# A change to a kernel

A Trainium2 kernel in raw Bass. Each change is traced through the code before it is run; then its result is given, and at the end why.

## The inputs

From the reference program:

~~~python
kernel_name = 'mk_decoder_postln_d2_seqx_r8_49f7e9'
~~~

The reference program's inputs, by name, type and shape:

~~~text
x: float32 [8, 56, 256]
ctx_2048: float32 [8, 1500, 256]
mask_BxS2_ik0: int32 [8, 1500]
L0_attn_Wq: float32 [256, 2048]
L0_attn_bq: float32 [2048]
L0_attn_Wk: float32 [256, 2048]
L0_attn_bk: float32 [2048]
L0_attn_Wv: float32 [256, 2048]
L0_attn_bv: float32 [2048]
L0_attn_Wo: float32 [2048, 256]
L0_attn_bo: float32 [256]
L0_xattn_Wq: float32 [256, 256]
L0_xattn_bq: float32 [256]
L0_xattn_Wkv: float32 [256, 512]
L0_xattn_bkv: float32 [512]
L0_xattn_Wp: float32 [256, 256]
L0_xattn_bp: float32 [256]
L0_ffn_w1: float32 [256, 256]
L0_ffn_w3: float32 [256, 256]
L0_ffn_w2: float32 [256, 256]
L0_ffn_wr: float32 [8, 256]
L1_attn_Wq: float32 [256, 256]
L1_attn_bq: float32 [256]
L1_attn_Wk: float32 [256, 256]
L1_attn_bk: float32 [256]
L1_attn_Wv: float32 [256, 256]
L1_attn_bv: float32 [256]
L1_attn_Wo: float32 [256, 256]
L1_attn_bo: float32 [256]
L1_xattn_Wq: float32 [256, 256]
L1_xattn_bq: float32 [256]
L1_xattn_Wk: float32 [256, 256]
L1_xattn_bk: float32 [256]
L1_xattn_Wv: float32 [256, 256]
L1_xattn_bv: float32 [256]
L1_xattn_Wo: float32 [256, 256]
L1_xattn_bo: float32 [256]
L1_xattn_ln_gamma: float32 [256]
L1_xattn_ln_beta: float32 [256]
L1_xattn_residual_scale: float32 []
L1_ffn_gate_weight: float32 [8, 256]
L1_ffn_gate_up_weights: float32 [8, 352, 256]
L1_ffn_down_weights: float32 [8, 256, 176]
L1_ffn_shared_gate_up: float32 [704, 256]
L1_ffn_shared_down: float32 [256, 352]
~~~

## The kernel

This version passes the check below. Parts that the changes do not touch are left out, as marked.

~~~python
from contextlib import ExitStack
import numpy as np
import concourse.bass as bass
from concourse import mybir
from concourse.alu_op_type import AluOpType as ALU
F32 = mybir.dt.float32
BF16 = mybir.dt.bfloat16
F16 = mybir.dt.float16
I16 = mybir.dt.int16
I32 = mybir.dt.int32
U32 = mybir.dt.uint32
ACT = mybir.ActivationFunctionType
# ... lines 13 to 19 left out
KP = 125
KT = KEYS // KP
H = 16
HD = D // H
DH0 = 128
EPS = 1e-5
LN255 = float(np.log(255.0))
MASKED = -1e30
E, F, FS = 8, 176, 352
UNIT = 2 * KP
V_STEP = 2
UNITS = KEYS // UNIT
PAIRS = H // 2
BLOCK = 500
BLOCKS = KEYS // BLOCK
TILES_PER_BLOCK = BLOCK // KP
LAG = 2
PRODUCT_LAG = 2
CUTS = 7
CHUNKS = 4
CHUNK = KEYS // CHUNKS
CHUNK_LOADS = 6
SPLIT_SCALE = 16.0
UNSCALE = 1.0 / (SPLIT_SCALE * SPLIT_SCALE)
ROUND_AT = 1024.0
K_PARTS = (0, 1, None, 0)
Q_PARTS = (0, 0, None, 1)
MAX_ROW = 32
# ... lines 48 to 66 stand in the diff
    done = [before]
    def link(instruction):
        done[0] += 1
        instruction.then_inc(sem, 1)
        engine.wait_ge(sem, done[0])
    return link
def bcast(ap, shape):
    return ap.broadcast_to(shape)
NORM_SEMS = "var_ready std_ready x_ready xT_psum xT_ready"
def norm_vector(nc, dve, link, k, s, y):
    link(nc.vector.tensor_tensor(k.sum[:], y, k.res[:], ALU.add))
    for t in range(TT):
        last = nc.vector.bn_stats(k.stats[:, t, :], k.sum[:, t, :])
    link(last)
    for t in range(TT):
        last = nc.vector.bn_aggr(k.mv[:, t, :], k.stats[:, t, :])
    last.then_inc(s["var_ready"], 1)
    dve.wait_ge(s["std_ready"], 1)
    link(nc.vector.reciprocal(k.rstd[:], k.std[:]))
    for t in range(TT):
        last = nc.vector.tensor_scalar(k.x_tok[:, t, :], k.sum[:, t, :], k.mv[:, t, 0:1],
                                       k.rstd[:, t:t + 1], ALU.subtract, ALU.mult)
    last.then_inc(s["x_ready"], 1)
def norm_scalar(nc, act, k, s, xT_psum):
    act.wait_ge(s["var_ready"], 1)
    nc.scalar.activation(k.std[:], k.mv[:, :, 1], ACT.Sqrt, bias=EPS).then_inc(s["std_ready"], 1)
    act.wait_ge(s["xT_psum"], 1)
    nc.scalar.activation(k.x_T[:], xT_psum, ACT.Copy).then_inc(s["xT_ready"], 1)
# ... lines 95 to 103 left out
ATT_SEMS = ("s_ready t_link shifted exp_done p_ready pT_ready pT_sbuf o_ready o_sbuf")
GROUPS = TT * H // 4
def attention_tensor(nc, pe, k, s, score_operands, value_product, sc, pt, o):
    for g in range(GROUPS + 3):
        if g < GROUPS:
            p, heads = g // 4, range(4 * (g % 4), 4 * (g % 4) + 4)
            if g >= 2:
                pe.wait_ge(s["shifted"], g - 1)
            for j, h in enumerate(heads):
# ... lines 113 to 134 left out
def attention_vector(nc, dve, k, s, add_term, sc):
# ... lines 136 to 140 left out
    for g in range(GROUPS + 1):
        if g < GROUPS:
# ... lines 143 to 148 left out
            nc.vector.tensor_reduce(k.row[:, g % 2, 0:4], k.shift[:, g % 2], AX.X, ALU.max, negate=True)\
                .then_inc(s["shifted"], 1)
# ... lines 151 to 159 left out
def attention_scalar(nc, act, k, s, pt, o, place_output):
    for g in range(GROUPS + 3):
        if g < GROUPS:
            act.wait_ge(s["shifted"], g + 1)
# ... lines 164 to 181 left out
def attention_buffers(nc, ctx, k):
    buffer = lambda name: ctx.enter_context(nc.sbuf_tensor(f"{name}_{k.phase}", [TP, 2, 4, TP], F32))
    k.shift, k.expo, k.prob, k.probT = buffer("shift"), buffer("expo"), buffer("prob"), buffer("probT")
    k.row = ctx.enter_context(nc.sbuf_tensor(f"row_{k.phase}", [TP, 2, 12], F32))
def layer0_attention(nc, k, d):
    k.phase = "a0"
    with ExitStack() as ctx:
# ... lines 189 to 204 left out
        s = k.sems("a0", "kv_w kv_bias kv_split kv_rows x wqk0 wqk1 wqk2 wqk3 wv wo bias qk_ready q_evac k_evac v_ready v_evac idm mask res y q_pair "
                   + ATT_SEMS + " " + NORM_SEMS)
        y = ps[0:TP, 6:8, :].rearrange("p b (t n) -> p (b t) n", n=D)
        sc, pt, o = [ps[:, i, :] for i in (0, 1)], [ps[:, i, :] for i in (2, 3)], [ps[:, i, :] for i in (4, 5)]
        with nc.Block() as block:
            @block.sync
            def _(sp):
                sp.dma_start(k.x_T[:], d["x_T"].rearrange("(c p) n -> p c n", p=128)).then_inc(s["x"], 16)
                for i in range(4):
                    of = slice(i * 4 * DH0, (i + 1) * 4 * DH0)
                    for n, name in enumerate(("a0_Wq", "a0_Wk")):
                        sp.dma_start(w[:, n, :, of], d[name].rearrange("(c p) n -> p c n", p=128)[:, :, of])\
                            .then_inc(s[f"wqk{i}"], 16)
                sp.dma_start(w[:, 2], d["a0_Wv"].rearrange("(c p) n -> p c n", p=128)).then_inc(s["wv"], 16)
                sp.dma_start(wo[:], d["a0_Wo"].rearrange("(h p) n -> p h n", p=128)).then_inc(s["wo"], 16)
                sp.dma_start(kv_bias, d["c0_bkv"]).then_inc(s["kv_bias"], 16)
                sp.dma_start(k.kv_w, d["c0_Wkv"].rearrange("(c p) n -> p c n", p=128)).then_inc(s["kv_w"], 16)
                sp.wait_ge(s["kv_split"], 6)
                for i in range(3):
                    sp.dma_start(k.kv_bias_rows[i:i + 1, :], bias_parts[0:1, i, :]).then_inc(s["kv_rows"], 16)
                sp.wait_ge(s["kv_w"], 16)
                sp.wait_ge(s["kv_rows"], 48)
            @block.gpsimd
            def _(pool):
# ... lines 229 to 258 left out
            @block.tensor
            def _(pe):
# ... lines 261 to 303 left out
            @block.scalar
            def _(act):
                act.dma_start(bqk[:], d["a0_bqk"]).then_inc(s["bias"], 16)
                act.dma_start(bv[:], d["a0_bv"].partition_broadcast(TP)).then_inc(s["bias"], 16)
                act.dma_start(bo[:], d["a0_bo"].partition_broadcast(TP)).then_inc(s["bias"], 16)
                act.dma_start(k.x_tok[:], d["x"].rearrange("(t p) n -> p t n", p=TP)).then_inc(s["bias"], 16)
                act.wait_ge(s["bias"], 64)
                for h in range(H):
                    act.wait_ge(s["qk_ready"], 2 * h + 1)
                    nc.scalar.activation(q_T[:, :, h], ps[:, 2 * (h % 2), 0:TOKENS], ACT.Identity,
                                         bias=bqk[:, 0, h:h + 1]).then_inc(s["q_evac"], 1)
                def place_output(g, bank):
                    h = 4 * (g % 4)
                    return nc.scalar.activation(
                        o_T[:, h:h + 4, (g // 4) * TP:(g // 4 + 1) * TP],
                        bank[:, 0:4 * TP].rearrange("p (j t) -> p j t", j=4), ACT.Copy)
                attention_scalar(nc, act, k, s, pt, o, place_output)
                norm_scalar(nc, act, k, s, ps[:, 0:2, 0:TOKENS])
            @block.vector
            def _(dve):
                link = linker(dve, s["res"])
                dve.wait_ge(s["bias"], 64)
                link(nc.vector.tensor_tensor(k.res[:], k.x_tok[:],
                                             bcast(bo[:].unsqueeze(1), [TP, TT, D]), ALU.add))
                for h in range(H):
                    dve.wait_ge(s["qk_ready"], 2 * h + 2)
                    nc.vector.tensor_scalar(k_T[:, h, :], ps[:, 2 * (h % 2) + 1, 0:TOKENS],
                                            bqk[:, 1, h:h + 1], None, ALU.add).then_inc(s["k_evac"], 1)
                for i in range(TT * 4):
                    t, n = i // 4, i % 4
                    dve.wait_ge(s["v_ready"], i + 1)
                    nc.vector.tensor_tensor(v[:, t, n * 512:(n + 1) * 512], ps[0:TP, 4 + i % 2, :],
                                            bv[:, n * 512:(n + 1) * 512], ALU.add).then_inc(s["v_evac"], 1)
                dve.wait_ge(s["mask"], 1)
                def add_term(g, out, scores):
                    return nc.vector.scalar_tensor_tensor(
                        out, scores[0:TP, 0:4 * TP].rearrange("p (j t) -> p j t", j=4), float(1.0 / np.sqrt(DH0)),
                        bcast(mask[:].unsqueeze(1), [TP, 4, TP]), ALU.mult, ALU.add)
                attention_vector(nc, dve, k, s, add_term, sc)
                dve.wait_ge(s["y"], 1)
                norm_vector(nc, dve, link, k, s, y)
def load_keys(sp, k, pair, chunk):
    at = slice(chunk * CHUNK, (chunk + 1) * CHUNK)
    for side in range(2):
        h = 2 * pair + side
        for j, part in enumerate(K_PARTS):
# ... lines 350 to 358 left out
ORDER = (("score", 0), ("score", 1), ("pair", 0), ("product", 0), ("one", 0), ("pair", 2), ("score", 2), ("score", 3),
         ("mixed", 0), ("product", 1), ("one", 1))
# ... lines 361 to 372 left out
def steps(T):
    scoring, again = T < PAIRS * BLOCKS, 0 <= second(T) < PAIRS * BLOCKS
    sides = side_halves(T)
    for what, i in ORDER:
        if what in ("pair", "one", "mixed") and scoring or what in ("score", "product") and again:
# ... lines 378 to 380 left out
        for _ in range(SIDE_EACH):
# ... lines 382 to 385 left out
def ring_places():
    at, n = {}, 0
    for T in range(TIMES):
        for what, i in steps(T):
            if what in ("pair", "one", "mixed"):
# ... lines 391 to 397 left out
def layer0_cross_attention(nc, k, d):
    with ExitStack() as ctx:
# ... lines 400 to 463 left out
        cs = k.sems("b0", "ones ones_row l0 l1 l2 kv k_max v_unit v_seen v_read k_scale k_inv k_int k_float k_back hi lo kT "
                   "placed stored vlink vzero v_reduced v_scale v_inv v_times v_int v_steps "
                   "q_load q q_link q_halves q_turned q_out q_stored")
        s = k.sems("c0", "side_w side_l0 side_l1 side_l2 k_given k_taken k_st0 k_st1 k_st2 v_given v_taken v_st0 v_st1 side_ones qx qx_zero q_mixed kx_ones w const "
                   "given taken rows link scored2 exp rounded vlink pv pv_sb tail ctx ctxT ctxT_sb y "
                   + NORM_SEMS)
# ... lines 470 to 497 left out
        def wait_unit(engine, sem, r, u, lag=0, per_unit=1):
            if isinstance(r, int) and r * IN_LOOP + u < lag:
                return
            engine.wait_ge(sem, per_unit * (r * IN_LOOP + (u - lag + 1)))
        with nc.Block() as block:
            @block.sync
            def _(sp):
# ... lines 505 to 538 left out
                def load_queries():
                    sp.wait_ge(cs["q_stored"], 16)
                    for side in range(2):
                        for j, part in enumerate(Q_PARTS):
# ... lines 543 to 610 left out
            @block.gpsimd
            def _(pool):
# ... lines 613 to 629 left out
                    behind(scale_back, r, 0, 1)
                    behind(low, r, 0, 1)
                rounds(pool, step, flush)
                for i in range(4):
                    pool.wait_ge(s["const"], i + 1)
                    of = slice((i % 2) * wide, (i % 2 + 1) * wide)
                    nc.gpsimd.affine_select(out=fold[:, of], in_=fold[:, of], compare_op=ALU.not_equal, fill=1.0,
                                            base=-32 * i, pattern=[[-1, wide]], channel_multiplier=1)\
                        .then_inc(s["const"], 1)
                pool.wait_ge(s["const"], 5)
                pool.wait_ge(cs["v_seen"], UNITS)
                nc.gpsimd.partition_all_reduce(v_reduced, v_max, KP, bass.bass_isa.ReduceOp.absmax)\
                    .then_inc(cs["v_reduced"], 1)
                pool.wait_ge(cs["v_inv"], 1)
                link = linker(pool, s["vlink"])
                def sum_values(group):
                    pool.wait_ge(cs["v_steps"], 8 * group + 8)
                    if group == 0:
                        pool.wait_ge(cs["stored"], (UNITS // 2) * 32)
                    tiles = v_steps[:, 16 * group:16 * group + 16, :].rearrange("p (j a) n -> p j a n", a=2)
                    link(nc.gpsimd.tensor_tensor(v_sums[:, group], tiles[:, 0], tiles[:, 1], ALU.add))
                    for j in range(2, 8):
                        link(nc.gpsimd.tensor_tensor(v_sums[:, group], v_sums[:, group], tiles[:, j], ALU.add))
                for i in range(KT // V_STEP):
                    at = v_rows[:, i * V_STEP:(i + 1) * V_STEP, :]
                    nc.gpsimd.tensor_tensor(at, at, bcast(v_inv.unsqueeze(1), [KP, V_STEP, D]), ALU.mult)\
                        .then_inc(cs["v_times"], 1)
# ... lines 657 to 662 stand in the diff
                                            ALU.add, ALU.mult).then_inc(s["rounded"], 1)
            @block.tensor
            def _(pe):
                pe.wait_ge(cs["ones"], 1)
                def project(r, u):
                    pe.wait_ge(loaded[u % 3], r * 32 + (u // 3 + 1) * 16)
                    wait_unit(pe, cs["k_int"], r, u, 3)
                    wait_unit(pe, cs["v_read"], r, u, 3)
                    for kv in range(2):
                        of = slice(kv * D, (kv + 1) * D)
                        bank = ps[0:KP, 2 * (u % 3) + kv, :]
                        nc.tensor.matmul(bank.rearrange("p (j n) -> p j n", j=2), ones[:],
                                         bcast(bias_rows[:, of].unsqueeze(1), [KP, 2, D]),
                                         start=True, stop=False, skip_group_check=True)
                        for j in range(2):
                            for c in range(C2):
                                last = nc.tensor.matmul(bank[:, j * D:(j + 1) * D],
                                                        rows[:, u % 3, c, j * KP:(j + 1) * KP],
                                                        kv_w[:, c, of], start=False, stop=(c == C2 - 1),
                                                        skip_group_check=True)
                    last.then_inc(cs["kv"], 1)
                def turn(r, u):
                    wait_unit(pe, cs["lo"], r, u)
                    wait_unit(pe, cs["placed"], r, u, 2)
                    for i in range(2):
                        for c in range(C2):
                            for j in range(2):
# ... lines 690 to 739 left out
                def mixed(T):
                    pair, at = divmod(T, BLOCKS)
                    n = place["mixed", T, 0]
# ... lines 743 to 786 left out
                def score(n):
# ... lines 788 to 790 left out
                    if n >= 2:
                        pe.wait_ge(s["exp"], n - 1)
# ... lines 793 to 838 left out
                for T in range(TIMES):
# ... lines 840 to 847 left out
                    for what, i in steps(T):
# ... lines 849 to 852 left out
                        elif what == "mixed":
                            mixed(T)
# ... lines 855 to 879 left out
            @block.vector
            def _(dve):
# ... lines 882 to 954 left out
                def last_maximum(pair):
                    T = (pair + 1) * BLOCKS - 1
                    return max(place["mixed", T, 0], place["one", T, 1])
# ... lines 958 to 1021 left out
                for T in range(TIMES):
# ... lines 1023 to 1026 left out
                    for what, i in steps(T):
# ... lines 1028 to 1032 left out
                        elif what == "mixed":
                            highest(place["mixed", T, 0], pair, 3, at)
# ... lines 1035 to 1040 left out
                        if at == 0 and T > 0 and what in ("pair", "one", "mixed"):
                            if cut == 0:
                                dve.wait_ge(s["taken"], last_maximum(pair - 1) + 1)
                            for _ in range(2 if what == "pair" else 1):
# ... lines 1045 to 1067 left out
            @block.scalar
            def _(act):
# ... lines 1070 to 1140 left out
                for n in range(PAIRS * KT):
# ... lines 1142 to 1144 left out
                    nc.scalar.activation(expo[:, n % SLOTS], ps[0:KP, 4 + 2 * (n % 2):6 + 2 * (n % 2), 0:TOKENS],
                                         ACT.Exp, scale=UNSCALE, bias=LN255).then_inc(s["exp"], 1)
# ... lines 1147 to 1152 left out
def route_shift(nc, link, k, logits, shifted):
    r = k.route
    link(nc.vector.tensor_reduce(r[:, :, 24], logits, AX.X, ALU.max, negate=True))
    nc.vector.tensor_tensor(r[:, :, 0:8], logits, bcast(r[:, :, 24:25], [TP, TT, E]), ALU.add)\
        .then_inc(shifted, 1)
def route_choose(nc, link, k, gates, normalise, chosen):
# ... lines 1159 to 1161 left out
    link(nc.vector.tensor_tensor(r[:, :, 0:8], r[:, :, 8:16], bcast(r[:, :, 26:27], [TP, TT, E]), ALU.mult))
    for t in range(TT):
        last = nc.vector.max(r[:, t, 16:24], r[:, t, 0:8])
    link(last)
    for t in range(TT):
        last = nc.vector.max_index(k.route_at[:, t, :], r[:, t, 16:24], r[:, t, 0:8])
    link(last)
    link(nc.vector.tensor_copy(k.route_idx[:], k.route_at[:]))
    if normalise:
        link(nc.vector.tensor_tensor(r[:, :, 27], r[:, :, 16], r[:, :, 17], ALU.add))
        link(nc.vector.reciprocal(r[:, :, 28], r[:, :, 27]))
        link(nc.vector.tensor_tensor(r[:, :, 16:18], r[:, :, 16:18], bcast(r[:, :, 28:29], [TP, TT, 2]),
                                     ALU.mult))
    for i in range(2):
        to = (r[:, :, 8:16], gates)[i]
        link(nc.vector.tensor_tensor(r[:, :, 29:37], bcast(k.expert[:].unsqueeze(1), [TP, TT, E]),
                                     bcast(k.route_idx[:, :, i:i + 1], [TP, TT, E]), ALU.is_equal))
        link(nc.vector.tensor_tensor(to, r[:, :, 29:37], bcast(r[:, :, 16 + i:17 + i], [TP, TT, E]), ALU.mult))
    nc.vector.tensor_tensor(gates, gates, r[:, :, 8:16], ALU.add).then_inc(chosen, 1)
def layer0_mlp(nc, k, d):
    with ExitStack() as ctx:
        sb = lambda n, sh, dt=F32: ctx.enter_context(nc.sbuf_tensor(n, sh, dt))
        w = sb("f0_w", [128, 3, C2, D])
        wr = sb("f0_wr", [128, C2, E])
        h1 = sb("f0_h1", [128, C2, TOKENS])
        h2 = sb("f0_h2", [TP, TT, D])
        gates = sb("f0_gates", [TP, TT, E])
# ... lines 1189 to 1203 stand in the diff
            def _(pool):
                nc.gpsimd.iota(k.expert_i[:], pattern=[[1, E]], base=0, channel_multiplier=0)\
                    .then_inc(s["iota"], 1)
                pool.wait_ge(s["iota"], 1)
# ... lines 1208 to 1225 stand in the diff
                                                start=(c == 0), stop=(c == C2 - 1))
                last.then_inc(s["h2"], 1)
                pe.wait_ge(s["h2_sb"], 1)
                pe.wait_ge(s["gates"], 1)
                for c in range(C2):
                    for t in range(TT):
                        last = nc.tensor.matmul(ps[:, 5, c * E:(c + 1) * E], h2[:, t, c * 128:(c + 1) * 128],
# ... lines 1233 to 1238 stand in the diff
                last.then_inc(s["y"], 1)
                norm_tensor(nc, pe, k, s, ps[:, 1:3, 0:TOKENS])
            @block.scalar
            def _(act):
                act.wait_ge(s["shifted"], 1)
                nc.scalar.activation(k.route[:, :, 8:16], k.route[:, :, 0:8], ACT.Exp).then_inc(s["exp"], 1)
                act.wait_ge(s["h1"], 1)
                nc.scalar.activation(h1[:], ps[:, 1:3, 0:TOKENS], ACT.Silu).then_inc(s["h1_sb"], 1)
                act.wait_ge(s["h2"], 1)
                nc.scalar.activation(h2[:], h2_ps, ACT.Silu).then_inc(s["h2_sb"], 1)
                norm_scalar(nc, act, k, s, ps[:, 1:3, 0:TOKENS])
            @block.vector
            def _(dve):
                link = linker(dve, s["link"])
                link(nc.vector.memset(y_sb[:], 0.0))
                link(nc.vector.tensor_copy(k.res[:], k.x_tok[:]))
                dve.wait_ge(s["logits"], 1)
                dve.wait_ge(s["iota"], 2)
                route_shift(nc, link, k, logits, s["shifted"])
                dve.wait_ge(s["exp"], 1)
                route_choose(nc, link, k, gates[:], True, s["gates"])
                dve.wait_ge(s["mixed"], 1)
                nc.vector.tensor_copy(mixed[:], ps[:, 5, 0:C2 * E].rearrange("p (c e) -> p c e", e=E))\
                    .then_inc(s["mixed_sb"], 1)
                dve.wait_ge(s["y"], 1)
                link(nc.vector.tensor_copy(y_sb[0:E, 0, :], ps[0:E, 6, 0:D]))
                norm_vector(nc, dve, link, k, s, y_sb[:])
def layer1_attention(nc, k, d):
    k.phase = "a1"
    with ExitStack() as ctx:
# ... lines 1269 to 1281 left out
        s = k.sems("a1", "qk q_sb k_sb v v_sb q_heads const mask head_mask term o_all oT oT_sb y link "
                   + ATT_SEMS + " " + NORM_SEMS)
        y = ps[0:TP, 6:8, :].rearrange("p b (t n) -> p (b t) n", n=D)
        v_ps = ps[0:TP, 4:6, :].rearrange("p b (t n) -> p (b t) n", n=D)
        sc, pt, o = [ps[:, i, :] for i in (0, 1)], [ps[:, i, :] for i in (2, 3)], [ps[:, i, :] for i in (4, 5)]
        slopes = [(2.0 ** (-2.0 ** -(np.log2(H) - 3))) ** (i + 1) for i in range(H)]
        with nc.Block() as block:
            @block.sync
            def _(sp):
                for n in range(4):
                    load_half(sp, k, n)
            @block.gpsimd
            def _(pool):
                nc.gpsimd.memset(k.head_mask[:], 1.0).then_inc(s["const"], 1)
                nc.gpsimd.iota(place_i[:].rearrange("p (b t) -> p b t", b=2), pattern=[[0, 2], [1, T]], base=0,
                               channel_multiplier=0).then_inc(s["const"], 1)
                pool.wait_ge(s["const"], 2)
                nc.gpsimd.affine_select(out=k.head_mask[:], in_=k.head_mask[:], compare_op=ALU.is_ge, fill=0.0,
                                        base=0, pattern=[[-HD, 8]], channel_multiplier=1).then_inc(s["const"], 1)
                nc.gpsimd.tensor_copy(place[:], place_i[:]).then_inc(s["mask"], 1)
                pool.wait_ge(s["const"], 3)
                nc.gpsimd.affine_select(out=k.head_mask[:], in_=k.head_mask[:], compare_op=ALU.is_ge, fill=0.0,
                                        base=HD - 1, pattern=[[HD, 8]], channel_multiplier=-1)\
                    .then_inc(s["head_mask"], 1)
                pool.wait_ge(s["mask"], 1)
                for h in range(H):
                    nc.gpsimd.tensor_scalar(term[:, h, :], place[:], float(-(T - 1)), float(np.float32(slopes[h])),
                                            ALU.add, ALU.mult).then_inc(s["const"], 1)
                pool.wait_ge(s["const"], 3 + H)
                nc.gpsimd.affine_select(out=term[:], in_=term[:], compare_op=ALU.is_ge, fill=MASKED, base=0,
                                        pattern=[[0, H], [-1, TP]], channel_multiplier=1).then_inc(s["const"], 1)
                pool.wait_ge(s["const"], 4 + H)
# ... lines 1314 to 1319 stand in the diff
                    for o_ in range(C2):
                        for c in range(C2):
                            last = nc.tensor.matmul(ps[:, 2 * n + o_, 0:TOKENS],
                                                    w[:, n, c, o_ * 128:(o_ + 1) * 128], k.x_T[:, c, :],
                                                    start=(c == 0), stop=(c == C2 - 1))
                    last.then_inc(s["qk"], 1)
                for t in range(TT):
                    for c in range(C2):
                        last = nc.tensor.matmul(v_ps[:, t, :], k.x_T[:, c, t * TP:(t + 1) * TP], w[:, 2, c, :],
                                                start=(c == 0), stop=(c == C2 - 1))
                last.then_inc(s["v"], 1)
                pe.wait_ge(s["q_heads"], C2)
                pe.wait_ge(s["k_sb"], C2)
                pe.wait_ge(s["v_sb"], 1)
                def score_operands(p, h):
                    return (q_heads[:, h // 8, h % 8, p * TP:(p + 1) * TP],
                            k_T[:, h // 8, p * TP:(p + 1) * TP])
                def value_product(out, p, h, j, probs):
                    return nc.tensor.matmul(out[0:TP, j * HD:(j + 1) * HD], probs, v[:, p, h * HD:(h + 1) * HD],
                                            start=True, stop=True)
                attention_tensor(nc, pe, k, s, score_operands, value_product, sc, pt, o)
                pe.wait_ge(s["o_sbuf"], GROUPS)
                transpose_rows(nc, k, ps[:, 0:2, 0:TOKENS], o_rows).then_inc(s["oT"], 1)
                pe.wait_ge(s["oT_sb"], 1)
                for t in range(TT):
                    for c in range(C2):
                        last = nc.tensor.matmul(y[:, t, :], o_T[:, c, t * TP:(t + 1) * TP], wo[:, c, :],
                                                start=(c == 0), stop=(c == C2 - 1))
                last.then_inc(s["y"], 1)
                norm_tensor(nc, pe, k, s, ps[:, 2:4, 0:TOKENS])
            @block.scalar
            def _(act):
                act.wait_ge(s["qk"], 1)
                for c in range(C2):
                    nc.scalar.activation(q_T[:, c, :], ps[:, c, 0:TOKENS], ACT.Identity,
                                         bias=bqk[:, 0, c:c + 1]).then_inc(s["q_sb"], 1)
                act.wait_ge(s["q_sb"], C2)
                act.wait_ge(s["head_mask"], 1)
                mask_heads(nc, k, q_heads, q_T).then_inc(s["q_heads"], 1)
                def place_output(g, bank):
                    h = 4 * (g % 4)
                    return nc.scalar.activation(o_rows[:, g // 4, h * HD:(h + 4) * HD], bank[0:TP, 0:4 * HD],
                                                ACT.Copy)
                attention_scalar(nc, act, k, s, pt, o, place_output)
                act.wait_ge(s["oT"], 1)
                nc.scalar.activation(o_T[:], ps[:, 0:2, 0:TOKENS], ACT.Copy).then_inc(s["oT_sb"], 1)
                norm_scalar(nc, act, k, s, ps[:, 2:4, 0:TOKENS])
            @block.vector
            def _(dve):
                link = linker(dve, s["link"])
                nc.vector.tensor_tensor(k.res[:], k.x_tok[:], bcast(bo[:].unsqueeze(1), [TP, TT, D]), ALU.add)
                dve.wait_ge(s["qk"], 2)
                for c in range(C2):
                    nc.vector.tensor_scalar(k_T[:, c, :], ps[:, 2 + c, 0:TOKENS], bqk[:, 1, c:c + 1], None,
                                            ALU.add).then_inc(s["k_sb"], 1)
                dve.wait_ge(s["v"], 1)
                nc.vector.tensor_tensor(v[:], v_ps, bcast(bv[:].unsqueeze(1), [TP, TT, D]), ALU.add)\
                    .then_inc(s["v_sb"], 1)
                dve.wait_ge(s["q_sb"], C2)
                dve.wait_ge(s["head_mask"], 1)
                nc.vector.tensor_tensor(q_heads[:, 0], bcast(q_T[:, 0:1, :], [128, 8, TOKENS]),
                                        bcast(k.head_mask[:].unsqueeze(2), [128, 8, TOKENS]), ALU.mult)\
                    .then_inc(s["q_heads"], 1)
                dve.wait_ge(s["term"], 1)
                def add_term(g, out, scores):
                    h = 4 * (g % 4)
                    return nc.vector.scalar_tensor_tensor(
                        out, scores[0:TP, 0:4 * TP].rearrange("p (j t) -> p j t", j=4), 1.0 / np.sqrt(HD),
                        term[:, h:h + 4, :], ALU.mult, ALU.add)
                attention_vector(nc, dve, k, s, add_term, sc)
                dve.wait_ge(s["y"], 1)
                norm_vector(nc, dve, link, k, s, y)
# ... lines 1392 to 1395 left out
def layer1_cross_attention(nc, k, d):
    with ExitStack() as ctx:
# ... lines 1398 to 1412 left out
        s = k.sems("c1", "experts q q_sb q_heads zero attend scored "
                   "clip exp pv link acc_sb turned rows merged ctx_out y rs var2 std2 " + NORM_SEMS)
        y = ps[0:TP, 0:2, :].rearrange("p b (t n) -> p (b t) n", n=D)
        def sequences(engine, tile, later=(), at_end=()):
# ... lines 1417 to 1426 left out
            for _, work in later:
                work(B - 1, 1)
        def since(engine, sem, n, lag):
            if isinstance(n, int) and n < lag:
                return
            engine.wait_ge(sem, n + (1 - lag))
# ... lines 1433 to 1440 left out
        with nc.Block() as block:
            @block.sync
            def _(sp):
                def load(n):
                    sp.wait_ge(s["pv"], (n - 3) * HALF_TILES)
                    load_half(sp, k, n)
                for n in range(4, 2 * B):
                    load(n)
                    if n - 4 < EXPERT_LOADS:
                        load_expert(sp, k, d, s["experts"], n - 4)
                sp.wait_ge(s["experts"], 16 * EXPERT_LOADS)
            @block.tensor
            def _(pe):
# ... lines 1454 to 1458 left out
                pe.wait_ge(s["zero"], 1)
                def product(b, parity, i):
                    n = b * TILES + i
                    since(pe, s["exp"], n, 0)
# ... lines 1463 to 1472 left out
                def tile(b, parity, i):
                    n = b * TILES + i
                    if i % HALF_TILES == 0:
                        pe.wait_ge(k.half_loaded[2 * parity + i // HALF_TILES], 32 * (b // 2 + 1))
# ... lines 1477 to 1513 left out
            @block.scalar
            def _(act):
# ... lines 1516 to 1523 left out
                def tile(b, parity, i):
# ... lines 1525 to 1528 left out
                    nc.scalar.activation(probs[:, i % 3], clipped[:, i % 2], ACT.Exp,
                                         scale=attend[:, 0, at], bias=attend[:, 1, at]).then_inc(s["exp"], 1)
# ... lines 1531 to 1539 left out
            @block.vector
            def _(dve):
                nc.vector.memset(ps[:, 6:8, :], 0.0).then_inc(s["zero"], 1)
# ... lines 1543 to 1552 left out
                def tile(b, parity, i):
                    n = b * TILES + i
                    since(dve, s["scored"], n, 0)
                    since(dve, s["exp"], n, 2)
# ... lines 1557 to 1638 left out
def load_half(sp, k, n):
# ... lines 1640 to 1642 left out
    sp.dma_start(k_T[:, parity, :, keys], k.k1_T.rearrange("(c p) n -> p c n", p=128)[:, :, n * HALF:(n + 1) * HALF])\
        .then_inc(k.half_loaded[n % 4], 16)
    sp.dma_start(v[:, parity, tiles].rearrange("p t h e -> p t (h e)"), k.v1.rearrange("(t p) n -> p t n", p=KP)[
        :, n * HALF_TILES:(n + 1) * HALF_TILES, :]).then_inc(k.half_loaded[n % 4], 16)
# ... lines 1647 to 1650 left out
def load_expert(sp, k, d, loaded, i):
    wr, wgu, sgu, wd = k.experts
# ... lines 1653 to 1656 left out
    elif i == 4:
        sp.dma_start(wr[:], d["f1_wr"].rearrange("(c p) n -> p c n", p=128)).then_inc(loaded, 16)
# ... lines 1659 to 1665 left out
def layer1_experts(nc, k, d):
    with ExitStack() as ctx:
        sb = lambda n, sh, dt=F32: ctx.enter_context(nc.sbuf_tensor(n, sh, dt))
        wr, wgu, sgu, wd = k.experts
        gates = sb("f1_gates", [TP, TT, E])
# ... lines 1671 to 1676 left out
        s = k.sems("f1", "logits shifted exp gates gT gT_sb sel select up silu mid inner down link "
                   "out " + NORM_SEMS)
        logits = ps[0:TP, 0, 0:TT * E].rearrange("p (t e) -> p t e", e=E)
        y = ps[0:TP, 6:8, :].rearrange("p b (t n) -> p (b t) n", n=D)
        with nc.Block() as block:
            @block.sync
            def _(sp):
                sp.wait_ge(s["x_ready"], 1)
                sp.dma_start(d["out"].rearrange("(t p) n -> p t n", p=TP), k.x_tok[:]).then_inc(s["out"], 16)
                sp.wait_ge(s["out"], 16)
            @block.gpsimd
            def _(pool):
                nc.gpsimd.memset(select[:], 1.0).then_inc(s["sel"], 1)
                pool.wait_ge(s["sel"], 1)
                nc.gpsimd.affine_select(out=select[:], in_=select[:], compare_op=ALU.is_ge, fill=0.0, base=0,
                                        pattern=[[1, E * F]], channel_multiplier=-F).then_inc(s["sel"], 1)
                pool.wait_ge(s["sel"], 2)
                nc.gpsimd.affine_select(out=select[:], in_=select[:], compare_op=ALU.is_ge, fill=0.0, base=F - 1,
                                        pattern=[[-1, E * F]], channel_multiplier=F).then_inc(s["select"], 1)
            @block.tensor
            def _(pe):
                for t in range(TT):
                    for c in range(C2):
                        last = nc.tensor.matmul(logits[:, t, :], k.x_T[:, c, t * TP:(t + 1) * TP], wr[:, c, :],
                                                start=(c == 0), stop=(c == C2 - 1))
                last.then_inc(s["logits"], 1)
                def up(n):
                    if n < 2:
                        pe.wait_ge(s["shifted"], 1)
# ... lines 1706 to 1714 left out
                    if n < EC:
                        if n == 0:
                            pe.wait_ge(s["gates"], 1)
                            for t in range(TT):
                                tr = nc.tensor.transpose(ps[0:E, 5, t * TP:(t + 1) * TP], gates[:, t, :],
# ... lines 1720 to 1738 left out
            @block.scalar
            def _(act):
                act.wait_ge(s["shifted"], 1)
                nc.scalar.activation(k.route[:, :, 8:16], k.route[:, :, 0:8], ACT.Exp).then_inc(s["exp"], 1)
                act.wait_ge(s["gT"], 1)
                nc.scalar.activation(gates_T[:], ps[0:E, 5, 0:TOKENS], ACT.Copy).then_inc(s["gT_sb"], 1)
                for n in range(EC + SC):
                    act.wait_ge(s["up"], n + 1)
                    if n >= 2:
                        act.wait_ge(s["inner"], n - 1)
                    nc.scalar.activation(silu[0:size(n), n % 2, :], ps[0:size(n), n % 2, 0:TOKENS], ACT.Silu)\
                        .then_inc(s["silu"], 1)
                act.wait_ge(s["var_ready"], 1)
                nc.scalar.activation(k.std[:], k.mv[:, :, 1], ACT.Sqrt, bias=EPS).then_inc(s["std_ready"], 1)
            @block.vector
            def _(dve):
                link = linker(dve, s["link"])
                link(nc.vector.tensor_copy(k.res[:], k.x_tok[:]))
                dve.wait_ge(s["logits"], 1)
                route_shift(nc, link, k, logits, s["shifted"])
                dve.wait_ge(s["exp"], 1)
                route_choose(nc, link, k, gates[:], False, s["gates"])
                for n in range(EC + SC):
                    r = size(n)
                    dve.wait_ge(s["silu"], n + 1)
                    if n >= 2:
                        dve.wait_ge(s["down"], n - 1)
                    if 1 <= n < EC:
                        dve.wait_ge(s["inner"], n)
                    to = mid[0:r, :] if n < EC else inner[0:r, n % 2, :]
                    nc.vector.tensor_tensor(to, silu[0:r, n % 2, :], ps[0:r, 2 + n % 2, 0:TOKENS], ALU.mult)\
                        .then_inc(s["mid"] if n < EC else s["inner"], 1)
                    if n < EC:
                        dve.wait_ge(s["mid"], n + 1)
                        nc.vector.tensor_tensor(inner[:, n % 2, :], mid[:], ps[:, 4 + n % 2, 0:TOKENS], ALU.mult)\
                            .then_inc(s["inner"], 1)
                dve.wait_ge(s["down"], EC + SC)
                norm_vector(nc, dve, link, k, s, y)
def program(nc, k, d, phases=99):
    ctx = k.ctx
    sb = lambda n, sh, dt=F32: ctx.enter_context(nc.sbuf_tensor(n, sh, dt))
    k.x_tok = sb("x_tok", [TP, TT, D])
    k.x_T = sb("x_T", [128, C2, TOKENS])
    k.res_all = sb("res", [128, TT * D])
    k.sum_all = sb("sum", [128, TT * D])
    k.res = k.res_all[0:TP, :].rearrange("p (t n) -> p t n", t=TT)
    k.sum = k.sum_all[0:TP, :].rearrange("p (t n) -> p t n", t=TT)
    k.stats = sb("stats", [TP, TT, 6])
    k.mv = sb("mv", [TP, TT, 2])
    k.std = sb("std", [TP, TT])
    k.rstd = sb("rstd", [TP, TT])
    k.shared_w = sb("shared_w", [128, 4 * D])
    k.shared_rows = sb("shared_rows", [KP, D])
    k.kv_w = k.shared_w[:].rearrange("p (c n) -> p c n", c=C2)
    k.kv_bias_rows = k.shared_rows[:].bitcast(BF16)
    k.ident = sb("ident", [128, 128])
    k.ident_h = sb("ident_h", [128, 128], F16)
    k.route = sb("route", [TP, TT, 37])
    k.route_at = sb("route_at", [TP, TT, 8], U32)
    k.route_idx = sb("route_idx", [TP, TT, 8])
    k.expert_i = sb("expert_i", [TP, E], I32)
    k.expert = sb("expert", [TP, E])
    k.head_mask = sb("head_mask", [128, 8])
    k.q_parts = nc.dram_tensor("q_parts", (2, D, TOKENS), F16).ap()
    k.k_parts = nc.dram_tensor("k_parts", (2, D, KEYS), F16).ap()
    k.k1_T = nc.dram_tensor("k1_T", (D, KEYS), F32).ap()
    k.v1 = nc.dram_tensor("v1", (KEYS, H * (HD + 1)), F32).ap()
    sublayers = [layer0_attention, layer0_cross_attention, layer0_mlp,
# ... lines 1807 to 1812 stand in the diff
                k.kx_floats = k.kx[:, 1, :].bitcast(F32)
# ... lines 1814 to 1827 stand in the diff
         for n, v in arrays.items()}
    d["out"] = nc.dram_tensor("out", (TOKENS, D), F32, kind="ExternalOutput").ap()
    with ExitStack() as ctx:
        program(nc, Core(nc, ctx), d, phases)
def layout(inputs):
    a = {n: np.asarray(v) for n, v in inputs.items()}
    chunked = lambda b: b.reshape(-1, 128).T
    x = a["x"].reshape(TOKENS, D)
    gu = a["L1_ffn_gate_up_weights"]
    out = {
        "x": x, "x_T": x.T, "ctx_T": a["ctx_2048"].reshape(KEYS, D).T,
        "mask": a["mask_BxS2_ik0"].reshape(KT, KP).T,
        "a0_Wq": a["L0_attn_Wq"], "a0_Wk": a["L0_attn_Wk"], "a0_Wv": a["L0_attn_Wv"], "a0_Wo": a["L0_attn_Wo"],
        "a0_bqk": np.stack([chunked(a["L0_attn_bq"]), chunked(a["L0_attn_bk"])], 1),
        "a0_bv": a["L0_attn_bv"], "a0_bo": a["L0_attn_bo"],
        "c0_Wq": a["L0_xattn_Wq"], "c0_bq": a["L0_xattn_bq"],
        "c0_Wkv": a["L0_xattn_Wkv"], "c0_bkv": a["L0_xattn_bkv"].reshape(1, 2 * D),
        "c0_Wp": a["L0_xattn_Wp"], "c0_bp": a["L0_xattn_bp"],
        "f0_w1": a["L0_ffn_w1"].T, "f0_w3": a["L0_ffn_w3"].T, "f0_w2": a["L0_ffn_w2"].T, "f0_wr": a["L0_ffn_wr"].T,
        "a1_Wqkv": np.stack([a["L1_attn_Wq"], a["L1_attn_Wk"], a["L1_attn_Wv"]]), "a1_Wo": a["L1_attn_Wo"],
        "a1_bqk": np.stack([chunked(a["L1_attn_bq"]), chunked(a["L1_attn_bk"])], 1),
        "a1_bv": a["L1_attn_bv"], "a1_bo": a["L1_attn_bo"],
        "c1_W": np.stack([a["L1_xattn_" + n].T for n in ("Wq", "Wk", "Wv", "Wo")]),
        "c1_bqk": np.stack([chunked(a["L1_xattn_bq"]), chunked(a["L1_xattn_bk"])], 1),
        "c1_bv": a["L1_xattn_bv"], "c1_bo": a["L1_xattn_bo"],
        "c1_gamma": a["L1_xattn_ln_gamma"], "c1_beta": a["L1_xattn_ln_beta"],
        "c1_scale": a["L1_xattn_residual_scale"].reshape(1),
        "f1_wr": a["L1_ffn_gate_weight"].T,
# ... lines 1856 to 1869 left out
~~~

## The check

Each version is built for the chip and then run in the instruction-level simulator with its race detector on. The run must end, and the outputs must be finite and agree with the reference within bounds. A version can fail by a data race, a semaphore race, a deadlock, NaN or inf, wrong values, a read of memory that it has not written, or a refusal by the build. The simulator fills memory that was never written with NaN and refuses most reads of bytes that still belong to an earlier tile.

## Change 1, to the kernel above

~~~diff
--- before.py
+++ after.py
@@ -48,19 +48,19 @@
 class Core:
     def __init__(self, nc, ctx):
         self.nc, self.ctx = nc, ctx
-        self.held = []
+        self.held, self.used = [], []
     def sem(self, name):
         self.held.append(self.nc.alloc_semaphore(name))
         return self.held[-1]
-    def renew_sems(self):
-        with self.nc.Block() as block:
-            @block.gpsimd
-            def _(pool):
-                for sem in self.held:
-                    pool.sem_clear(sem)
-        for sem in self.held:
+    def clear_sems(self, pool):
+        for sem in self.used:
+            pool.sem_clear(sem)
+    def release_sems(self):
+        for sem in self.used:
             self.nc.release_semaphore(sem)
-        self.held = []
+        self.used = []
+    def retire_sems(self):
+        self.used, self.held = self.held, []
     def sems(self, prefix, names):
         return {n: self.sem(f"{prefix}_{n}") for n in names.split()}
 def linker(engine, sem, before=0):
@@ -657,6 +657,7 @@
                     pool.wait_ge(cs["v_times"], i + 1)
                 for group in range(KT // 16):
                     sum_values(group)
+                k.clear_sems(pool)
                 for n in range(PAIRS * KT):
                     pool.wait_ge(s["exp"], n + 1)
                     nc.gpsimd.tensor_scalar(probs[:, n % SLOTS], expo[:, n % SLOTS], ROUND_AT, 1.0,
@@ -1189,15 +1190,15 @@
         mixed = sb("f0_mixed", [128, C2, E])
         y_sb = sb("f0_y", [TP, TT, D])
         ps = ctx.enter_context(nc.psum_tensor("f0_ps", [128, 8, 512], F32))
-        s = k.sems("f0", "w layer1 logits shifted exp gates h1 h1_sb h2 h2_sb mixed mixed_sb y link zero iota " + NORM_SEMS)
+        s = k.sems("f0", "wr w1 w3 w2 layer1 logits shifted exp gates h1 h1_sb h2 h2_sb mixed mixed_sb y link zero iota " + NORM_SEMS)
         logits = ps[0:TP, 0, 0:TT * E].rearrange("p (t e) -> p t e", e=E)
         h2_ps = ps[0:TP, 3:5, :].rearrange("p b (t n) -> p (b t) n", n=D)
         with nc.Block() as block:
             @block.sync
             def _(sp):
-                for i, n in enumerate(("f0_w1", "f0_w3", "f0_w2")):
-                    sp.dma_start(w[:, i], d[n].rearrange("(c p) n -> p c n", p=128)).then_inc(s["w"], 16)
-                sp.dma_start(wr[:], d["f0_wr"].rearrange("(c p) n -> p c n", p=128)).then_inc(s["w"], 16)
+                sp.dma_start(wr[:], d["f0_wr"].rearrange("(c p) n -> p c n", p=128)).then_inc(s["wr"], 16)
+                for i, n in enumerate(("w1", "w3", "w2")):
+                    sp.dma_start(w[:, i], d["f0_" + n].rearrange("(c p) n -> p c n", p=128)).then_inc(s[n], 16)
                 loads = load_attention(sp, k, d, s["layer1"])
                 sp.wait_ge(s["layer1"], 16 * loads)
             @block.gpsimd
@@ -1208,18 +1209,20 @@
                 nc.gpsimd.tensor_copy(k.expert[:], k.expert_i[:]).then_inc(s["iota"], 1)
             @block.tensor
             def _(pe):
-                pe.wait_ge(s["w"], 64)
+                pe.wait_ge(s["wr"], 16)
                 for t in range(TT):
                     for c in range(C2):
                         last = nc.tensor.matmul(logits[:, t, :], k.x_T[:, c, t * TP:(t + 1) * TP], wr[:, c, :],
                                                 start=(c == 0), stop=(c == C2 - 1))
                 last.then_inc(s["logits"], 1)
+                pe.wait_ge(s["w1"], 16)
                 for o in range(C2):
                     for c in range(C2):
                         last = nc.tensor.matmul(ps[:, 1 + o, 0:TOKENS], w[:, 0, c, o * 128:(o + 1) * 128],
                                                 k.x_T[:, c, :], start=(c == 0), stop=(c == C2 - 1))
                 last.then_inc(s["h1"], 1)
                 pe.wait_ge(s["h1_sb"], 1)
+                pe.wait_ge(s["w3"], 16)
                 for t in range(TT):
                     for c in range(C2):
                         last = nc.tensor.matmul(h2_ps[:, t, :], h1[:, c, t * TP:(t + 1) * TP], w[:, 1, c, :],
@@ -1233,6 +1236,7 @@
                                                 gates[:, t, :], start=(t == 0), stop=(t == TT - 1))
                 last.then_inc(s["mixed"], 1)
                 pe.wait_ge(s["mixed_sb"], 1)
+                pe.wait_ge(s["w2"], 16)
                 for c in range(C2):
                     last = nc.tensor.matmul(ps[0:E, 6, 0:D], mixed[:, c, :], w[:, 2, c, :],
                                             start=(c == 0), stop=(c == C2 - 1))
@@ -1314,6 +1318,7 @@
                 nc.gpsimd.affine_select(out=term[:, :, 0:T], in_=term[:, :, 0:T], compare_op=ALU.is_ge,
                                         fill=MASKED, base=T - 1, pattern=[[0, H], [0, T]], channel_multiplier=-1)\
                     .then_inc(s["term"], 1)
+                k.clear_sems(pool)
             @block.tensor
             def _(pe):
                 for n in range(2):
@@ -1807,6 +1812,10 @@
                  layer1_attention, layer1_cross_attention, layer1_experts]
     with ExitStack() as cross, ExitStack() as own:
         for n, sublayer in enumerate(sublayers[:phases]):
+            if n in (1, 3):
+                k.retire_sems()
+            if n in (2, 4):
+                k.release_sems()
             if n == 1:
                 k.v_scale = cross.enter_context(nc.sbuf_tensor("v_scale", [KP, D], F32))
                 k.kx = cross.enter_context(nc.sbuf_tensor("kx", [128, 2, KEYS], F16))
@@ -1814,14 +1823,11 @@
                 k.kx_loaded = [[k.sem(f"kx_loaded{slot}{c}") for c in range(CHUNKS)] for slot in range(2)]
             if n == 2:
                 cross.close()
+                k.half_loaded = [k.sem(f"c1_half{i}") for i in range(4)]
                 attention_weights(nc, ctx, own, k)
             if n == 4:
                 own.close()
                 expert_weights(nc, ctx, k)
-            if n in (2, 5):
-                k.renew_sems()
-            if n == 2:
-                k.half_loaded = [k.sem(f"c1_half{i}") for i in range(4)]
             sublayer(nc, k, d)
 def build(nc, arrays, phases=99):
     d = {n: nc.dram_tensor(f"in_{n}", v.shape, mybir.dt.from_np(v.dtype), kind="ExternalInput").ap()
~~~

### Trace

1. Hunks in order.
- `Core`: `renew_sems` (its own Block, clear, release) is split into `clear_sems(pool)` and `release_sems()`, which act on `used`, and `retire_sems()`, which moves `held` into `used`.
- Layer 0 cross attention, pool: `k.clear_sems(pool)` after the `sum_values` loop.
- MLP: semaphore `w` becomes `wr w1 w3 w2`; the `wr` load moves first; PE waits are split before the h1, h2 and y matmuls.
- Layer 1 attention, pool: `k.clear_sems(pool)` after the last `affine_select`.
- `program`: retire at n=1 and n=3, release at n=2 and n=4; `half_loaded` is allocated at n=2 after the release and before the sublayer; the renewals at n=2 and n=5 go.

2. Contents of the lists by hand. `sem()` appends every new semaphore to `held`.
- n=0: `held` = whatever was made before, plus a0's.
- n=1: retire gives `used` = those, `held` = []. Then eight `kx_loaded`, the b0 and c0 sets, and perhaps unseen ones join `held`.
- n=2: release frees `used`, now []. `half_loaded` (four, via `k.sem`) goes into `held`, then f0's set.
- n=3: retire gives `used` = kx_loaded, b0, c0, half_loaded, f0; `held` = []. Then a1's set.
- n=4: release frees all of `used`.
So the four `half_loaded` semaphores are in the list cleared during n=3 and freed at n=4.

3. First clear, n=1. Question: can a clear of an a0 semaphore meet a live use? The a0 set is used inside the Block of `layer0_attention`. Its sync program ends on its own waits, and its printed waits all belong to that sublayer. The pool clears in the next sublayer's Block, after the pool chain including `pool.wait_ge(cs["v_steps"], ...)`. The printed lines of sublayer 1 use `cs` and `s` of b0 and c0 and `kx_loaded`, none of them in `used`. Semaphores from before n=0 are in lines left out. The printed lines raise no conflict here.

4. MLP splits. The `wr` load increments `wr` by 16, and PE waits for 16 before reading `wr`. `w[:, 0]` is read after `w1` 16, `w[:, 1]` after `w3` 16, and `w[:, 2]` after `w2` 16. The loop `("w1", "w3", "w2")` fills indices 0, 1, 2 from `f0_w1`, `f0_w3`, `f0_w2`, the same mapping as before. Each semaphore now counts exactly one DMA, so 16 means that this one landed; the Trainium skill's DMA page says that only the full 16 means all data landed. No printed line still uses `s["w"]` in this sublayer. The DVE waits (`logits`, `iota` 2, `exp`, `mixed` and `y` among them) are unchanged. This hunk holds.

5. Removed Block at n=2. It cleared and released the a0, b0 and c0 sets between sublayers. The a0 clear is now step 3's, while b0 and c0 are cleared in n=3. Semaphore numbers at n=3: b0 is 18+10+7=35, c0 is 21+15+5=41, `kx_loaded` 8, half 4, f0 19+5=24, a1 15+9+5=29, together 141 plus the unseen ones, against the 256 on the core of the skill's overview, of which some are reserved. Space is not an evident problem.

6. Second clear, n=3. Question: who increments `half_loaded` during this sublayer? `layer1_attention` sync: `for n in range(4): load_half(sp, k, n)`. Each `load_half` issues two DMAs, printed as `.then_inc(k.half_loaded[n % 4], 16)` twice. So n=0 raises half_loaded[0] to 32, n=1 raises [1] to 32, n=2 raises [2], and n=3 raises [3] to 32. No visible line in that sync block waits on the pool.

The pool in the same Block runs memset, iota, two `affine_select` on the head mask, a `tensor_copy` to `place`, 16 `tensor_scalar` on `term`, and two more selects. It then runs `for sem in self.used: pool.sem_clear(sem)`, with `half_loaded` in `used` by step 2. The last select increments `s["term"]`, and no wait stands between it and the clears. None of the pool's printed waits (`const`, `mask`) concerns the loads. The sync DMAs and the pool's clears are therefore unordered within the Block.

7. Is there a filter or a re-registration that keeps the four out? `clear_sems` goes over `self.used` without a condition. `retire_sems` swaps the whole list. The allocation `k.half_loaded = [k.sem(f"c1_half{i}") ...]` uses `k.sem`, which appends to `held`, at n=2, before the retire at n=3. In the version before, the allocation also followed the clearing at n=2, but the next clearing was at n=5, after cross attention. The distinction is exactly that the four now belong to the retired generation while still in use.

8. Consequence. Consumer in n=4, PE: `pe.wait_ge(k.half_loaded[2 * parity + i // HALF_TILES], 32 * (b // 2 + 1))`.
- First trip: b=0, parity 0, i=0, so half_loaded[0] must be at least 32. If both loads of half 0 landed before the clear, the value is 0 and the 32 are lost. If one landed, 16 remain. If neither, 32 arrive.
- Middle trip: b=2, parity 0, i=0 wants 64. Sync's `load(4)` first waits `s["pv"] >= (4-3)*HALF_TILES`, so PE must already have passed half 0.
With increments lost, PE waits for ever at b=0, and sync waits on `pv`: a hang. With partly landed loads it depends on timing. In every case the clear is an operation on a semaphore that different DMAs increment and that PE waits on, and no wait orders the clear against those increments.

9. The release at n=4 adds to it. `release_sems()` frees `half_loaded` before `layer1_cross_attention` allocates c1's set, so a c1 semaphore may take the same hardware number while `load_half` and PE still use it. What the allocator hands out is not printed. This is a second path to the same kind of fault, met later.

10. Remaining places. The other members of `used` at n=3 (kx_loaded, b0, c0, f0) have no printed user in `layer1_attention` or later. The `layer1` loads are waited for by sync inside the MLP: `sp.wait_ge(s["layer1"], 16 * loads)`. At n=5 no renewal remains, and the f1 set is merely added: 14+5 on top of a1's and c1's.

11. Weighing. The MLP hunk and the first clear hold on the printed lines. The second clear meets the outstanding `half_loaded` increments in the same Block, on every schedule unordered, and the race detector is on. A hang in the PE wait of the next sublayer would be met later than the clear itself, and only where increments had landed first. Forecast: a semaphore race on `c1_half0..3` in layer 1 attention, with the deadlock as the next likely report.

Verdict before the run: it fails with a semaphore race (chance of passing: 3 in 100).

### Result

The version failed with a semaphore race.

~~~text
SemaphoreRace: Pool (I-20161) clears semaphore 219:c1_half0 from 32 to 0 but is not ordered after these increments of it, which may then land after it:
  SP (I-20036) (incremented it to 16)
  SP (I-20037) (incremented it to 32)
~~~

## Trying a fix

Step 6, with step 7, found this fault: Pool's I-20161 clears 219:c1_half0, while SP's I-20036 and I-20037 are the unordered increments to 16 and 32. The four semaphores must stay outside `held`, which also prevents the early release of step 9.

~~~diff
--- before.py
+++ after.py
@@ -1824,5 +1824,5 @@
             if n == 2:
                 cross.close()
-                k.half_loaded = [k.sem(f"c1_half{i}") for i in range(4)]
+                k.half_loaded = [nc.alloc_semaphore(f"c1_half{i}") for i in range(4)]
                 attention_weights(nc, ctx, own, k)
             if n == 4:
~~~

Allocated directly, the four never enter `held` or `used`, so neither the clear in layer 1 attention nor the release at n=4 reaches them, and their counts live through both sublayers. Their place in the allocation order stays, so the peak at n=3 is unchanged. The risk is the f0 set, which follows them in the clearing list and was not reached before the report; its loads are waited for in the MLP, so a pass is likely. Chance of passing: 90 in 100.

The patched version passed the check.

The run bears out the cause and the forecast: with the four semaphores outside `held`, both the clear during n=3 and the release at n=4 pass them by. The patch cures the fault, adds no wait and gives up no overlap; the four are simply neither cleared nor released again. The try says that they must stay outside `held`; that is one way and not the only one. Allocated through `k.sem` at n=3, after `retire_sems()`, they would enter a `held` that no later step retires, clears or releases, and no printed line uses them before that. That the f0 clears are safe is borne out in the simulator as well. The patched version was not run on a chip.

## Why change 1 failed

The rule that decides the case is the one the message applies: a clear must be ordered after every increment that came before it in the count, or that increment may land after it. Before the change the four were allocated after the clearing at n=2, and the next `renew_sems` came at n=5, after their last use.

A run on a chip could hang (not run): with 32 erased, PE's first `pe.wait_ge(k.half_loaded[...], 32 * (b // 2 + 1))` never passes, and `load(4)` waits on `pv`, which needs PE.

The trace in hindsight. The forecast was right. Step 6, with the list tracing of steps 2 and 7, decided it.

False in the trace: step 5, "c0 is 21+15+5=41": the strings hold 20+15+5=40, so "together 141" is 140. Step 10, "14+5": the f1 set is 15+5=20. Step 8, "With partly landed loads it depends on timing": if one load's 16 are erased, the count stops at 16, below 32, and `load(4)` is blocked, so that hangs too.

Step 9's early release is absent from the patched version, because the four are not in `used` at n=4; whether a number was reused stays open. Step 3, "Semaphores from before n=0 are in lines left out": `Core.__init__` starts with empty lists, and `build` and `program`, which are printed whole, call neither `k.sem` nor `k.sems` before n=0, so no older semaphore is in `used`. Step 3 also says that the printed lines of sublayer 1 use `kx_loaded`; they show only its allocation in `program`.

To carry over. When semaphores are cleared by generation inside a working Block, check for each semaphore in the retired list that every earlier increment of it, by a DMA or by an engine, is ordered before the clear, and that no wait still to come counts on those increments; the sublayer that allocates it need not be the one that ends its use.
